# Shorter start and tail: first reorders moved to VectorE, a second transpose bank at the start, reordered first loads, and the top tower split into two column ranges

A Trainium2 kernel in raw Bass, reviewed for correctness before it was run.

## The reference

~~~python
import numpy as np
import jax
import jax.numpy as jnp
def _softmax(x, axis=-1):
    return jax.nn.softmax(x, axis=axis)
def _gelu(x):
    return jax.nn.gelu(x, approximate=True)
def _silu(x):
    return jax.nn.silu(x)
def _sigmoid(x):
    return jax.nn.sigmoid(x)
def _layernorm(x, axis=-1, eps=1e-05):
    m = jnp.mean(x, axis=axis, keepdims=True)
    v = jnp.var(x, axis=axis, keepdims=True)
    return (x - m) / jnp.sqrt(v + eps)
def _scatter_add(tgt, idx, src, axis=0):
    return tgt.at[idx].add(src)
def _segment_sum(src, seg, n):
    return jax.ops.segment_sum(src, seg, n)
kernel_name = 'mk_dlrm_tower_d1_rec_r8_ccd749'
def setup_inputs(seed: int=0):
    np.random.seed(seed)
    _w = jnp.asarray
    def _rec_inputs():
        import jax
        import jax.numpy as jnp
        _tk = jax.random.key(seed)
        dense_ctx = jax.random.normal(jax.random.fold_in(_tk, 190), (512, 16), jnp.float32)
        ids = jnp.stack([jax.random.randint(jax.random.fold_in(_tk, 200 + f), (512,), 0, v, jnp.int32) for f, v in enumerate([1250, 1250, 1000, 1000, 1000, 1000, 12500, 1250, 125000, 1000, 1250, 1250, 125000, 125000, 1000, 1250, 1250, 1250, 1000, 12500, 12500, 1000, 1250, 1000, 12500, 1250, 1250, 1000, 1000, 12500, 125000, 1000])], axis=1)
        tbl_0 = 0.05 * jax.random.normal(jax.random.fold_in(_tk, 500 + 0), (1250, 32), jnp.float32)
        tbl_1 = 0.05 * jax.random.normal(jax.random.fold_in(_tk, 500 + 1), (1250, 32), jnp.float32)
        tbl_2 = 0.05 * jax.random.normal(jax.random.fold_in(_tk, 500 + 2), (1000, 32), jnp.float32)
        tbl_3 = 0.05 * jax.random.normal(jax.random.fold_in(_tk, 500 + 3), (1000, 32), jnp.float32)
        tbl_4 = 0.05 * jax.random.normal(jax.random.fold_in(_tk, 500 + 4), (1000, 32), jnp.float32)
        tbl_5 = 0.05 * jax.random.normal(jax.random.fold_in(_tk, 500 + 5), (1000, 32), jnp.float32)
        tbl_6 = 0.05 * jax.random.normal(jax.random.fold_in(_tk, 500 + 6), (12500, 32), jnp.float32)
        tbl_7 = 0.05 * jax.random.normal(jax.random.fold_in(_tk, 500 + 7), (1250, 32), jnp.float32)
        tbl_8 = 0.05 * jax.random.normal(jax.random.fold_in(_tk, 500 + 8), (125000, 32), jnp.float32)
        tbl_9 = 0.05 * jax.random.normal(jax.random.fold_in(_tk, 500 + 9), (1000, 32), jnp.float32)
        tbl_10 = 0.05 * jax.random.normal(jax.random.fold_in(_tk, 500 + 10), (1250, 32), jnp.float32)
        tbl_11 = 0.05 * jax.random.normal(jax.random.fold_in(_tk, 500 + 11), (1250, 32), jnp.float32)
        tbl_12 = 0.05 * jax.random.normal(jax.random.fold_in(_tk, 500 + 12), (125000, 32), jnp.float32)
        tbl_13 = 0.05 * jax.random.normal(jax.random.fold_in(_tk, 500 + 13), (125000, 32), jnp.float32)
        tbl_14 = 0.05 * jax.random.normal(jax.random.fold_in(_tk, 500 + 14), (1000, 32), jnp.float32)
        tbl_15 = 0.05 * jax.random.normal(jax.random.fold_in(_tk, 500 + 15), (1250, 32), jnp.float32)
        tbl_16 = 0.05 * jax.random.normal(jax.random.fold_in(_tk, 500 + 16), (1250, 32), jnp.float32)
        tbl_17 = 0.05 * jax.random.normal(jax.random.fold_in(_tk, 500 + 17), (1250, 32), jnp.float32)
        tbl_18 = 0.05 * jax.random.normal(jax.random.fold_in(_tk, 500 + 18), (1000, 32), jnp.float32)
        tbl_19 = 0.05 * jax.random.normal(jax.random.fold_in(_tk, 500 + 19), (12500, 32), jnp.float32)
        tbl_20 = 0.05 * jax.random.normal(jax.random.fold_in(_tk, 500 + 20), (12500, 32), jnp.float32)
        tbl_21 = 0.05 * jax.random.normal(jax.random.fold_in(_tk, 500 + 21), (1000, 32), jnp.float32)
        tbl_22 = 0.05 * jax.random.normal(jax.random.fold_in(_tk, 500 + 22), (1250, 32), jnp.float32)
        tbl_23 = 0.05 * jax.random.normal(jax.random.fold_in(_tk, 500 + 23), (1000, 32), jnp.float32)
        tbl_24 = 0.05 * jax.random.normal(jax.random.fold_in(_tk, 500 + 24), (12500, 32), jnp.float32)
        tbl_25 = 0.05 * jax.random.normal(jax.random.fold_in(_tk, 500 + 25), (1250, 32), jnp.float32)
        tbl_26 = 0.05 * jax.random.normal(jax.random.fold_in(_tk, 500 + 26), (1250, 32), jnp.float32)
        tbl_27 = 0.05 * jax.random.normal(jax.random.fold_in(_tk, 500 + 27), (1000, 32), jnp.float32)
        tbl_28 = 0.05 * jax.random.normal(jax.random.fold_in(_tk, 500 + 28), (1000, 32), jnp.float32)
        tbl_29 = 0.05 * jax.random.normal(jax.random.fold_in(_tk, 500 + 29), (12500, 32), jnp.float32)
        tbl_30 = 0.05 * jax.random.normal(jax.random.fold_in(_tk, 500 + 30), (125000, 32), jnp.float32)
        tbl_31 = 0.05 * jax.random.normal(jax.random.fold_in(_tk, 500 + 31), (1000, 32), jnp.float32)
        _rk = jax.random.fold_in(_tk, 7)
        W_top1 = 0.0830455 * jax.random.normal(jax.random.fold_in(_tk, 801), (145, 512), jnp.float32)
        W_top2 = 0.0441942 * jax.random.normal(jax.random.fold_in(_tk, 802), (512, 256), jnp.float32)
        W_top3 = 0.0625 * jax.random.normal(jax.random.fold_in(_tk, 803), (256, 1), jnp.float32)
        b_top1 = jnp.zeros((512,), jnp.float32)
        b_top2 = jnp.zeros((256,), jnp.float32)
        return (dense_ctx, ids, tbl_0, tbl_1, tbl_2, tbl_3, tbl_4, tbl_5, tbl_6, tbl_7, tbl_8, tbl_9, tbl_10, tbl_11, tbl_12, tbl_13, tbl_14, tbl_15, tbl_16, tbl_17, tbl_18, tbl_19, tbl_20, tbl_21, tbl_22, tbl_23, tbl_24, tbl_25, tbl_26, tbl_27, tbl_28, tbl_29, tbl_30, tbl_31, W_top1, b_top1, W_top2, b_top2, W_top3)
    dense_ctx, ids, tbl_0, tbl_1, tbl_2, tbl_3, tbl_4, tbl_5, tbl_6, tbl_7, tbl_8, tbl_9, tbl_10, tbl_11, tbl_12, tbl_13, tbl_14, tbl_15, tbl_16, tbl_17, tbl_18, tbl_19, tbl_20, tbl_21, tbl_22, tbl_23, tbl_24, tbl_25, tbl_26, tbl_27, tbl_28, tbl_29, tbl_30, tbl_31, W_top1, b_top1, W_top2, b_top2, W_top3 = _rec_inputs()
    def _L0_rec_setup():
        import jax, jax.numpy as jnp
        import numpy as np
        def _cin(x, Ws, bs):
            B, F, D = x.shape
            h = x
            directs = []
            n_layers = len(Ws)
            for i, (W, b) in enumerate(zip(Ws, bs)):
                O = W.shape[0]
                H = h.shape[1]
                z = jnp.einsum('bhd,bmd,ohm->bod', h, x, W.reshape(O, H, F))
                z = jax.nn.relu(z + b[None, :, None])
                if i < n_layers - 1:
                    half = O // 2
                    h, direct = (z[:, :half, :], z[:, half:, :])
                else:
                    direct = z
                directs.append(direct)
            out = jnp.concatenate(directs, axis=1)
            return jnp.sum(out, axis=-1)
        key = jax.random.key(seed)
        ks = jax.random.split(key, 4)
        B, F, D = (256, 32, 32)
        x = jax.random.normal(ks[0], (B, F, D), dtype=jnp.float32)
        W0 = jax.random.normal(ks[1], (128, 32 * F), dtype=jnp.float32) * 0.05
        W1 = jax.random.normal(ks[2], (128, 64 * F), dtype=jnp.float32) * 0.05
        W2 = jax.random.normal(ks[3], (1, 64 * F), dtype=jnp.float32) * 0.05
        return {'x': x, 'W0': W0, 'b0': jnp.zeros((128,), jnp.float32), 'W1': W1, 'b1': jnp.zeros((128,), jnp.float32), 'W2': W2, 'b2': jnp.zeros((1,), jnp.float32)}
    _L0_rec_all = _L0_rec_setup()
    _L0_rec_in = {k: v for k, v in _L0_rec_all.items() if k in ('W0', 'b0', 'W1', 'b1', 'W2', 'b2')}
    del _L0_rec_all
    return {'dense_ctx': dense_ctx, 'ids': ids, 'tbl_0': tbl_0, 'tbl_1': tbl_1, 'tbl_2': tbl_2, 'tbl_3': tbl_3, 'tbl_4': tbl_4, 'tbl_5': tbl_5, 'tbl_6': tbl_6, 'tbl_7': tbl_7, 'tbl_8': tbl_8, 'tbl_9': tbl_9, 'tbl_10': tbl_10, 'tbl_11': tbl_11, 'tbl_12': tbl_12, 'tbl_13': tbl_13, 'tbl_14': tbl_14, 'tbl_15': tbl_15, 'tbl_16': tbl_16, 'tbl_17': tbl_17, 'tbl_18': tbl_18, 'tbl_19': tbl_19, 'tbl_20': tbl_20, 'tbl_21': tbl_21, 'tbl_22': tbl_22, 'tbl_23': tbl_23, 'tbl_24': tbl_24, 'tbl_25': tbl_25, 'tbl_26': tbl_26, 'tbl_27': tbl_27, 'tbl_28': tbl_28, 'tbl_29': tbl_29, 'tbl_30': tbl_30, 'tbl_31': tbl_31, 'W_top1': W_top1, 'b_top1': b_top1, 'W_top2': W_top2, 'b_top2': b_top2, 'W_top3': W_top3, 'L0_rec_W0': _L0_rec_in['W0'], 'L0_rec_b0': _L0_rec_in['b0'], 'L0_rec_W1': _L0_rec_in['W1'], 'L0_rec_b1': _L0_rec_in['b1'], 'L0_rec_W2': _L0_rec_in['W2'], 'L0_rec_b2': _L0_rec_in['b2']}
def reference(dense_ctx, ids, tbl_0, tbl_1, tbl_2, tbl_3, tbl_4, tbl_5, tbl_6, tbl_7, tbl_8, tbl_9, tbl_10, tbl_11, tbl_12, tbl_13, tbl_14, tbl_15, tbl_16, tbl_17, tbl_18, tbl_19, tbl_20, tbl_21, tbl_22, tbl_23, tbl_24, tbl_25, tbl_26, tbl_27, tbl_28, tbl_29, tbl_30, tbl_31, W_top1, b_top1, W_top2, b_top2, W_top3, L0_rec_W0, L0_rec_b0, L0_rec_W1, L0_rec_b1, L0_rec_W2, L0_rec_b2):
    import jax
    import jax.numpy as jnp
    def _L0_rec_ref(x, W0, b0, W1, b1, W2, b2):
        import jax, jax.numpy as jnp
        import numpy as np
        def _cin(x, Ws, bs):
            B, F, D = x.shape
            h = x
            directs = []
            n_layers = len(Ws)
            for i, (W, b) in enumerate(zip(Ws, bs)):
                O = W.shape[0]
                H = h.shape[1]
                z = jnp.einsum('bhd,bmd,ohm->bod', h, x, W.reshape(O, H, F))
                z = jax.nn.relu(z + b[None, :, None])
                if i < n_layers - 1:
                    half = O // 2
                    h, direct = (z[:, :half, :], z[:, half:, :])
                else:
                    direct = z
                directs.append(direct)
            out = jnp.concatenate(directs, axis=1)
            return jnp.sum(out, axis=-1)
        return _cin(x, (W0, W1, W2), (b0, b1, b2))
    e = jnp.stack([tbl_0[ids[:, 0]], tbl_1[ids[:, 1]], tbl_2[ids[:, 2]], tbl_3[ids[:, 3]], tbl_4[ids[:, 4]], tbl_5[ids[:, 5]], tbl_6[ids[:, 6]], tbl_7[ids[:, 7]], tbl_8[ids[:, 8]], tbl_9[ids[:, 9]], tbl_10[ids[:, 10]], tbl_11[ids[:, 11]], tbl_12[ids[:, 12]], tbl_13[ids[:, 13]], tbl_14[ids[:, 14]], tbl_15[ids[:, 15]], tbl_16[ids[:, 16]], tbl_17[ids[:, 17]], tbl_18[ids[:, 18]], tbl_19[ids[:, 19]], tbl_20[ids[:, 20]], tbl_21[ids[:, 21]], tbl_22[ids[:, 22]], tbl_23[ids[:, 23]], tbl_24[ids[:, 24]], tbl_25[ids[:, 25]], tbl_26[ids[:, 26]], tbl_27[ids[:, 27]], tbl_28[ids[:, 28]], tbl_29[ids[:, 29]], tbl_30[ids[:, 30]], tbl_31[ids[:, 31]]], axis=1)
    z = _L0_rec_ref(e, L0_rec_W0, L0_rec_b0, L0_rec_W1, L0_rec_b1, L0_rec_W2, L0_rec_b2)
    z = z.reshape(z.shape[0], -1)
    h = jnp.concatenate([z, dense_ctx], axis=1)
    h = jnp.maximum(h @ W_top1 + b_top1, 0.0)
    h = jnp.maximum(h @ W_top2 + b_top2, 0.0)
    y = h @ W_top3
    return y
_drawn_inputs = setup_inputs
def setup_inputs(seed=0):
    import zlib
    import numpy as np
    out = dict(_drawn_inputs(seed))
    spreads = {'b_top1': (0.0, 2.0),
     'b_top2': (0.0, 0.437),
     'L0_rec_b0': (0.0, 0.1),
     'L0_rec_b1': (0.0, 0.1)}
    factors = {'tbl_0': 8.0,
     'tbl_1': 8.0,
     'tbl_2': 8.0,
     'tbl_3': 8.0,
     'tbl_4': 8.0,
     'tbl_5': 8.0,
     'tbl_6': 8.0,
     'tbl_7': 8.0,
     'tbl_8': 8.0,
     'tbl_9': 8.0,
     'tbl_10': 8.0,
     'tbl_11': 8.0,
     'tbl_12': 8.0,
     'tbl_13': 8.0,
     'tbl_14': 8.0,
     'tbl_15': 8.0,
     'tbl_16': 8.0,
     'tbl_17': 8.0,
     'tbl_18': 8.0,
     'tbl_19': 8.0,
     'tbl_20': 8.0,
     'tbl_21': 8.0,
     'tbl_22': 8.0,
     'tbl_23': 8.0,
     'tbl_24': 8.0,
     'tbl_25': 8.0,
     'tbl_26': 8.0,
     'tbl_27': 8.0,
     'tbl_28': 8.0,
     'tbl_29': 8.0,
     'tbl_30': 8.0,
     'tbl_31': 8.0,
     'L0_rec_W0': 8.0,
     'L0_rec_W1': 3.576,
     'L0_rec_W2': 8.0,
     'dense_ctx': 3.491}
    for name, (base, spread) in spreads.items():
        noise = np.random.default_rng([zlib.crc32(name.encode()), seed]).standard_normal(out[name].shape)
        drawn = base * np.exp(spread * noise) if base else spread * noise
        out[name] = jnp.asarray(drawn.astype(out[name].dtype))
    for name, factor in factors.items():
        out[name] = (out[name] * factor).astype(out[name].dtype)
    return out
~~~

## The kernel before

This version passed the check below.

~~~python
from contextlib import ExitStack
import concourse.bass as bass
from concourse import mybir
F32 = mybir.dt.float32
F32R = mybir.dt.float32r
I32 = mybir.dt.int32
ALU = mybir.AluOpType
ACT = mybir.ActivationFunctionType
AX = mybir.AxisListType
B, F, D = 512, 32, 32
H = 64
O = 2 * H
NDENSE = 16
U1, U2 = 512, 256
P = 128
NT = B // P
DC = 8
KC = D // DC
NCH = NT * KC
C = P * DC
HC = C // 2
Q4 = C // 4
G4 = P // F
NS = F // G4
SLO = NS // 2
RING = 2
SRING = 2
PAIRS0 = SLO // 2
PAIRS1 = NS // 2
PAIRS = PAIRS0 + PAIRS1
XQR = 4
def build(nc, tables, ids, dense_t, w0a, w0b, w0r, w1, w2, bias_cin, b2, wt1a, wt1b, bt1, wt2, bt2, wt3,
          ident_in, ones_in, mask_in, y_out):
    scratch = nc.dram_tensor("x_fields", (NCH, 2 * F, C), F32).ap()
    with ExitStack() as ctx:
        def sb(name, shape, dt=F32):
            return ctx.enter_context(nc.sbuf_tensor(name, shape, dt))
        def ps(name, shape):
            return ctx.enter_context(nc.psum_tensor(name, shape, F32))
        def sem(name):
            return ctx.enter_context(nc.semaphore(name))
        ids_sb = sb("ids_sb", [P, F], I32)
        gathered = sb("gathered", [P, F, D])
        emb = sb("emb", [P, 2, DC, G4, F])
        x4 = sb("x4", [P, 2, C])
        xs_lo = sb("xs_lo", [P, 2, SLO, C])
        xs_hi = sb("xs_hi", [P, SLO, C])
        x16 = sb("x16", [F, 2, C])
        xq = sb("xq", [P, XQR, Q4])
        hid = sb("hid", [P, 2, 2, C])
        prod = sb("prod", [P, RING, 2, C])
        raw = sb("raw", [P, 2, C])
        part_hi = sb("part_hi", [P, SRING, 2, C], F32R)
        part_lo = sb("part_lo", [P, SRING, 2, C], F32R)
        prod16 = sb("prod16", [2 * F, HC])
        direct = sb("direct", [P, 2, C])
        h1 = sb("h1", [P, C])
        qprod = sb("qprod", [P, Q4])
        z2 = sb("z2", [4, KC, Q4])
        dsum = sb("dsum", [P, KC, P])
        z2sum = sb("z2sum", [4, F])
        feat = sb("feat", [P, B])
        feat_small = sb("feat_small", [4 + NDENSE, B])
        hid1 = x4[:].rearrange("p s (i b) -> p (s i) b", b=B)
        hid2 = hid[:, 0, 0, :].rearrange("p (i b) -> p i b", b=B)
        y_sb = sb("y_sb", [P, NT])
        w0_sb = sb("w0_sb", [P, SLO, O])
        w0b_sb = raw[:, 0, 0:SLO * O].rearrange("p (t o) -> p t o", o=O)
        w0r_sb = sb("w0r_sb", [2 * F, O])
        w1_sb = sb("w1_sb", [P, NS, O])
        w1_hi = sb("w1_hi", [P, NS, O], F32R)
        w1_lo = sb("w1_lo", [P, NS, O], F32R)
        w1b_sb = hid[:, 0, 0, :].rearrange("p (t o) -> p t o", o=O)
        w2_sb = sb("w2_sb", [P, F])
        bias_sb = sb("bias_sb", [P, 2])
        b2_sb = sb("b2_sb", [4, 1])
        wt1a_sb = sb("wt1a_sb", [P, U1])
        wt1b_sb = sb("wt1b_sb", [4 + NDENSE, U1])
        bt1_sb = sb("bt1_sb", [P, U1 // P])
        wt2_sb = sb("wt2_sb", [P, U1 // P, U2])
        bt2_sb = sb("bt2_sb", [P, U2 // P])
        wt3_sb = sb("wt3_sb", [P, U2 // P])
        ident = sb("ident", [P, P])
        ones = sb("ones", [P, 4])
        mask = sb("mask", [4, 4, F])
        z0_ps = ps("z0_ps", [P, 2, HC])
        z1_ps = ps("z1_ps", [P, 2, HC])
        t_ps = ps("t_ps", [P, DC // 2, P])
        q_ps = ps("q_ps", [P, 512])
        s_ps = ps("s_ps", [P, 512])
        s_w = sem("w_loaded")
        s_ids = sem("ids_loaded")
        s_gather = sem("rows_gathered")
        s_emb = sem("emb_ready")
        s_t = sem("transposed")
        s_x4 = sem("x4_ready")
        s_store = [sem(f"x_stored{i}") for i in range(2)]
        s_lo = [sem(f"lo_loaded{i}") for i in range(2)]
        s_hi = sem("hi_loaded")
        s_x16 = [sem(f"x16_loaded{i}") for i in range(2)]
        s_xq = [sem(f"xq_loaded{i}") for i in range(XQR)]
        s_fold = sem("w0_folded")
        s_prod = sem("prod_ready")
        s_used = sem("prod_used")
        s_raw = sem("raw_ready")
        s_part_hi = sem("part_hi_ready")
        s_part_lo = sem("part_lo_ready")
        s_parts_used = sem("parts_used")
        s_p16 = sem("prod16_ready")
        s_p16u = sem("prod16_used")
        s_hid = sem("hid_ready")
        s_z0e = sem("z0_copied")
        s_z1e = sem("z1_copied")
        s_q = sem("q_ready")
        s_qp = sem("qprod_ready")
        s_s = sem("s_ready")
        s_z2 = sem("z2_ready")
        s_dsum = sem("dsum_ready")
        s_z2s = sem("z2sum_ready")
        s_feat = sem("feat_ready")
        s_m1 = sem("tower1_ready")
        s_m1e = sem("tower1_copied")
        s_m2 = sem("tower2_ready")
        s_m2e = sem("tower2_copied")
        s_y = sem("y_ready")
        s_ye = sem("y_copied")
        s_out = sem("y_stored")
        s_apart = sem("waits_apart")
        def pairs0(g, r, i):
            return i if isinstance(g, int) and KC * g + r == 0 else PAIRS * (KC * g + r - 1) + PAIRS0 + i
        def pairs1(g, r, i):
            last = isinstance(g, int) and KC * g + r == NCH - 1
            return PAIRS * (KC * g + r) + PAIRS0 + i + (0 if last else PAIRS0)
        def ring0(g, r, i):
            return (pairs0(0, r, i) if isinstance(g, int) and g == 0 else PAIRS * (r - 1) + PAIRS0 + i) % RING
        def ring1(g, r, i):
            return (pairs1(g, r, i) if isinstance(g, int) else pairs1(0, r, i)) % RING
        def wait_apart(eng, semaphore, value):
            eng.wait_ge(semaphore, value)
            eng.sem_inc(s_apart, 1)
        block = ctx.enter_context(nc.Block())
        def stages(eng, stage):
            stage(0, 0)
            stage(0, 1)
            with eng.Fori(0, NT - 1) as g:
                for r in range(2, 2 + KC):
                    stage(g, r)
            stage(NT - 1, 2)
            stage(NT - 1, 3)
        def after(g, r):
            last = isinstance(g, int) and g == NT - 1
            return not (isinstance(g, int) and g == 0 and r == 0), not (last and r == 3), not last
        @block.gpsimd
        def _(pool):
            def gather(g, first):
                pool.dma_start(ids_sb[:], ids[bass.ds(g, 1), :, :].rearrange("t p f -> (t p) f")).then_inc(s_ids, 16)
                wait_apart(pool, s_ids, 16 * (g + 1))
                if not first:
                    wait_apart(pool, s_emb, KC * g)
                for f in range(F):
                    pool.indirect_dma_start(
                        out=gathered[:, f, :], out_offset=None, in_=tables[f],
                        in_offset=bass.IndirectOffsetOnAxis(ap=ids_sb[:, f:f + 1], axis=0),
                    ).then_inc(s_gather, 16)
                wait_apart(pool, s_gather, 16 * F * (g + 1))
                for k in range(KC):
                    if not first or k >= 2:
                        wait_apart(pool, s_t, 2 * (KC * g + k - 1))
                    src = gathered[:, :, DC * k:DC * k + DC].rearrange("p f d -> p d f")
                    pool.tensor_copy(emb[:, k % 2, :, :, :],
                                     src.unsqueeze(2).broadcast_to([P, DC, G4, F])).then_inc(s_emb, 1)
            gather(0, True)
            with pool.Fori(1, NT) as g:
                gather(g, False)
        @block.sync
        def _(sp):
            def shifted(c, at, tiles):
                row = scratch[bass.ds(c, 1), at:at + 1, 0:1]
                return bass.AP(row.tensor, row.offset, [[C, F], [G4 * C, tiles], [1, C]],
                               runtime_checks=row.runtime_checks)
            def spread(g, k):
                c = KC * g + k
                p = k % 2
                first = isinstance(g, int)
                wait_apart(sp, s_x4, 2 * (c + 1))
                rows = scratch[bass.ds(c, 1), :, :].rearrange("a m n -> (a m) n")
                sp.dma_start(rows, x4[0:2 * F, p, :]).then_inc(s_store[p], 16)
                wait_apart(sp, s_store[p], 16 * ((KC // 2) * g + k // 2 + 1))
                if not first or k >= 2:
                    wait_apart(sp, s_prod, pairs1(g, k - 2, PAIRS1 // 2))
                for q in range(G4):
                    sp.dma_start(xs_lo[F * q:F * q + F, p, :, :], shifted(c, q, SLO)).then_inc(s_lo[p], 16)
                if not first or k >= 2:
                    wait_apart(sp, s_p16, 2 * (c - 1))
                sp.dma_start(x16[:, p, :], rows[F // 2:F // 2 + F, :]).then_inc(s_x16[p], 16)
                if first and k == 0:
                    spread_hi(0, 0)
                if not first:
                    wait_apart(sp, s_qp, c - 3)
                for j in range(4):
                    sp.dma_start(xq[F * j:F * j + F, k, :], rows[0:F, Q4 * j:Q4 * j + Q4]).then_inc(s_xq[k], 16)
                if not first or k >= 2:
                    spread_hi(g, k - 1)
            def spread_hi(g, r):
                c = KC * g + r
                if not isinstance(g, int) or c > 0:
                    wait_apart(sp, s_prod, pairs1(g, r - 1, PAIRS1))
                for q in range(G4):
                    sp.dma_start(xs_hi[F * q:F * q + F, :, :], shifted(c, G4 * SLO + q, SLO)).then_inc(s_hi, 16)
            for k in range(KC):
                spread(0, k)
            with sp.Fori(1, NT) as g:
                for k in range(KC):
                    spread(g, k)
            spread_hi(NT - 1, KC - 1)
            sp.wait_ge(s_ye, 1)
            sp.dma_start(y_out.rearrange("(p t) o -> p (t o)", t=NT), y_sb[:]).then_inc(s_out, 16)
            sp.wait_ge(s_out, 16)
        @block.scalar
        def _(act):
            loads = [(ident[:], ident_in), (w0_sb[:], w0a), (w0b_sb, w0b), (w0r_sb[:], w0r),
                     (bias_sb[:], bias_cin), (w1_sb[:], w1[:, 0, :, :]), (w1b_sb, w1[:, 1, :, :]), (w2_sb[H:P, :], w2), (b2_sb[:], b2),
                     (ones[:], ones_in), (mask[:], mask_in), (feat_small[4:4 + NDENSE, :], dense_t),
                     (wt1a_sb[:], wt1a), (wt1b_sb[:], wt1b), (bt1_sb[:], bt1), (wt2_sb[:], wt2),
                     (bt2_sb[:], bt2), (wt3_sb[:], wt3)]
            for dst, src in loads:
                act.dma_start(dst, src).then_inc(s_w, 16)
            def copy_x(g, r, half):
                c = KC * g + r
                act.wait_ge(s_t, 2 * c + half + 1)
                if half == 0 and not (isinstance(g, int) and g == 0 and r < 2):
                    act.wait_ge(s_p16, 2 * (c - 1))
                    act.wait_ge(s_store[r % 2], 16 * ((KC // 2) * g + r // 2))
                dst = x4[:, r % 2, :].rearrange("p (b d) -> p b d", d=DC)
                nc.scalar.activation(dst[:, :, half * DC // 2:(half + 1) * DC // 2],
                                     t_ps[:].rearrange("p d b -> p b d"), ACT.Copy).then_inc(s_x4, 1)
            def round_part(g, r, i):
                n = PAIRS1 * (KC * g + r) + i
                act.wait_ge(s_raw, n + 1)
                if not isinstance(n, int) or n >= SRING:
                    act.wait_ge(s_parts_used, n - SRING + 1)
                nc.scalar.activation(part_hi[:, i % SRING, :, :], raw[:], ACT.Copy).then_inc(s_part_hi, 1)
            def copy_z0(g, r, rounds):
                c = KC * g + r
                s = r % 2
                act.wait_ge(s_p16u, c + 1)
                if not (isinstance(g, int) and g == 0 and r < 2):
                    act.wait_ge(s_prod, pairs1(g, r - 2, PAIRS1))
                z = z0_ps[:].rearrange("p h n -> p (h n)")
                def relu(out, lo, n):
                    return nc.scalar.activation(out, z[lo:lo + n, :], ACT.Relu, bias=bias_sb[lo:lo + n, 0:1])
                relu(hid[0:H, s, 0, :], 0, H)
                relu(hid[H:P, s, 0, :], 0, H)
                if rounds:
                    round_part(g, r - 1, 1)
                for q in range(G4):
                    last = relu(hid[F * q:F * q + F, s, 1, :], F * ((q + 1) % 2), F)
                last.then_inc(s_hid, 1)
                if not (isinstance(g, int) and g == 0 and r < 2):
                    act.wait_ge(s_dsum, c - 1)
                relu(direct[H:P, s, :], H, H).then_inc(s_z0e, 1)
            def copy_z1(g, r):
                c = KC * g + r
                act.wait_ge(s_parts_used, PAIRS1 * (c + 1))
                z = z1_ps[:].rearrange("p h n -> p (h n)")
                nc.scalar.activation(direct[0:H, r % 2, :], z[0:H, :], ACT.Relu, bias=bias_sb[0:H, 1:2])
                if after(g, r)[0]:
                    act.wait_ge(s_q, c)
                nc.scalar.activation(h1[H:P, :], z[H:P, :], ACT.Relu, bias=bias_sb[H:P, 1:2]).then_inc(s_z1e, 1)
            def copy_z2(g, r):
                c = KC * g + r
                act.wait_ge(s_s, c + 1)
                if r % KC == 0 and not (isinstance(g, int) and g == 0 and r == 0):
                    act.wait_ge(s_z2s, g + r // KC)
                nc.scalar.activation(z2[:, r % KC, :], s_ps[0:4, 0:Q4], ACT.Relu,
                                     bias=b2_sb[:, 0:1]).then_inc(s_z2, 1)
            def stage(g, r):
                before, next1, next2 = after(g, r)
                round_part(g, r, 0)
                if next2:
                    copy_x(g, r + 2, 0)
                if next1:
                    copy_z0(g, r + 1, True)
                else:
                    round_part(g, r, 1)
                if next2:
                    copy_x(g, r + 2, 1)
                for i in range(2, PAIRS1):
                    round_part(g, r, i)
                if before:
                    copy_z2(g, r - 1)
                copy_z1(g, r)
            act.wait_ge(s_w, 16 * len(loads))
            for r in range(2):
                copy_x(0, r, 0)
                copy_x(0, r, 1)
            copy_z0(0, 0, False)
            stages(act, stage)
            copy_z2(NT - 1, KC - 1)
            for i in range(U1 // P):
                act.wait_ge(s_m1, i + 1)
                bank = (z0_ps, z1_ps)[i // 2][:, i % 2, :]
                nc.scalar.activation(hid1[:, i, :], bank, ACT.Relu, bias=bt1_sb[:, i:i + 1]).then_inc(s_m1e, 1)
            for i in range(U2 // P):
                act.wait_ge(s_m2, i + 1)
                bank = (t_ps[:].rearrange("p d b -> p (d b)"), q_ps[:])[i]
                nc.scalar.activation(hid2[:, i, :], bank, ACT.Relu, bias=bt2_sb[:, i:i + 1]).then_inc(s_m2e, 1)
            act.wait_ge(s_y, 1)
            nc.scalar.activation(y_sb[:], s_ps[:, 0:NT], ACT.Copy).then_inc(s_ye, 1)
        @block.vector
        def _(dve):
            dve.wait_ge(s_w, 16 * 18)
            for at in ((slice(F, 2 * F), slice(0, 1)), (slice(2 * F, P), slice(0, 1)), (slice(0, P), slice(1, SLO))):
                dve.tensor_tensor(w0_sb[at[0], at[1], :], w0_sb[at[0], at[1], :], w0b_sb[at[0], at[1], :],
                                  ALU.add).then_inc(s_fold, 1)
            dve.tensor_copy(w1_hi[:], w1b_sb).then_inc(s_fold, 1)
            dve.wait_ge(s_fold, 4)
            dve.tensor_tensor(w1_lo[:], w1b_sb, w1_hi[:], ALU.subtract).then_inc(s_fold, 1)
            def pair(n, to, x0, x1):
                if not isinstance(n, int) or n >= RING:
                    dve.wait_ge(s_used, n - RING + 1)
                dve.tensor_tensor(prod[:, to, :, :], x0.unsqueeze(1).broadcast_to([P, 2, C]), x1,
                                  ALU.mult).then_inc(s_prod, 1)
            def layer0(g, r):
                c = KC * g + r
                s = r % 2
                dve.wait_ge(s_x4, 2 * (c + 1))
                dve.wait_ge(s_lo[s], 16 * G4 * ((KC // 2) * g + r // 2 + 1))
                for i in range(PAIRS0):
                    pair(pairs0(g, r, i), ring0(g, r, i), x4[:, s, :], xs_lo[:, s, 2 * i:2 * i + 2, :])
                dve.wait_ge(s_x16[s], 16 * ((KC // 2) * g + r // 2 + 1))
                if not (isinstance(g, int) and g == 0 and r == 0):
                    dve.wait_ge(s_p16u, c)
                for j in range(2):
                    last = dve.tensor_tensor(prod16[F * j:F * j + F, :], x4[0:F, s, HC * j:HC * j + HC],
                                             x16[:, s, HC * j:HC * j + HC], ALU.mult)
                    last.then_inc(s_p16, 1)
            def layer1(g, r, i, between=None):
                c = KC * g + r
                s = r % 2
                n = PAIRS1 * c + i
                if i == 0:
                    dve.wait_ge(s_hid, c + 1)
                if i == PAIRS1 // 2:
                    dve.wait_ge(s_hi, 16 * G4 * (c + 1))
                t = 2 * i
                xs = xs_lo[:, s, t:t + 2, :] if t < SLO else xs_hi[:, t - SLO:t - SLO + 2, :]
                if not isinstance(n, int) or n > 0:
                    dve.wait_ge(s_part_lo, n)
                dve.tensor_tensor(raw[:], hid[:, s, 1, :].unsqueeze(1).broadcast_to([P, 2, C]), xs,
                                  ALU.mult).then_inc(s_raw, 1)
                pair(pairs1(g, r, i), ring1(g, r, i), hid[:, s, 0, :], xs)
                if between:
                    between(g, r - 1)
                dve.wait_ge(s_part_hi, n + 1)
                if not isinstance(n, int) or n >= SRING:
                    dve.wait_ge(s_parts_used, n - SRING + 1)
                dve.tensor_tensor(part_lo[:, i % SRING, :, :], raw[:], part_hi[:, i % SRING, :, :],
                                  ALU.subtract).then_inc(s_part_lo, 1)
            def sum_direct(g, r):
                c = KC * g + r
                dve.wait_ge(s_z1e, c + 1)
                k = r % KC
                dve.tensor_reduce(dsum[:, k, :], direct[:, r % 2, :].rearrange("p (b d) -> p b d", d=DC),
                                  AX.X, ALU.add).then_inc(s_dsum, 1)
                if k == KC - 1:
                    dve.wait_ge(s_dsum, c + 1)
                    gb = g + r // KC
                    dve.tensor_reduce(feat[:, bass.ts(gb, P)], dsum[:].rearrange("p k b -> p b k"),
                                      AX.X, ALU.add).then_inc(s_feat, 1)
            def layer2(g, r):
                c = KC * g + r
                dve.wait_ge(s_q, c + 1)
                dve.wait_ge(s_xq[r % KC], 64 * (g + r // KC + 1))
                if not (isinstance(g, int) and g == 0 and r == 0):
                    dve.wait_ge(s_s, c)
                dve.tensor_tensor(qprod[:], q_ps[:, 0:Q4], xq[:, r % KC, :], ALU.mult).then_inc(s_qp, 1)
            def sum_z2(g, r):
                gb = g + r // KC
                dve.wait_ge(s_z2, KC * (gb + 1))
                dve.tensor_reduce(z2sum[:], z2[:].rearrange("p k (b d) -> p b k d", d=DC),
                                  AX.XY, ALU.add).then_inc(s_z2s, 1)
                dve.wait_ge(s_z2s, gb + 1)
                dve.tensor_tensor(feat_small[0:4, bass.ts(gb, P)].rearrange("p (j b) -> p j b", j=4),
                                  z2sum[:].unsqueeze(1).broadcast_to([4, 4, F]), mask[:],
                                  ALU.mult).then_inc(s_feat, 1)
            def stage(g, r):
                before, next1, _ = after(g, r)
                if next1:
                    layer0(g, r + 1)
                for i in range(PAIRS1):
                    layer1(g, r, i, {1: sum_direct, 2: layer2}.get(i) if before else None)
                    if i == 1 and (r - 2) % KC == KC - 1 and not (isinstance(g, int) and g == 0):
                        sum_z2(g, r - 2)
            layer0(0, 0)
            stages(dve, stage)
            sum_direct(NT - 1, KC - 1)
            layer2(NT - 1, KC - 1)
            sum_z2(NT - 1, KC - 1)
        @block.tensor
        def _(pe):
            def transposes(g, r, half):
                c = KC * g + r
                pe.wait_ge(s_emb, c + 1)
                if half or not (isinstance(g, int) and g == 0 and r == 0):
                    pe.wait_ge(s_x4, 2 * c + half)
                for i in range(DC // 2):
                    last = pe.transpose(t_ps[:, i, :], emb[:, r % 2, half * DC // 2 + i, :, :].rearrange("p q f -> p (q f)"),
                                        ident[:])
                last.then_inc(s_t, 1)
            def matmuls(n, at, out, weights, start, stop):
                pe.wait_ge(s_prod, n + 1)
                for j in range(2):
                    for half in range(2):
                        last = pe.matmul(out[:, half, :], weights[j],
                                         prod[:, at, j, HC * half:HC * half + HC],
                                         start=start and j == 0, stop=stop and j == 1)
                last.then_inc(s_used, 1)
                return last
            def matmuls_parts(g, r, i):
                pe.wait_ge(s_part_lo, PAIRS1 * (KC * g + r) + i + 1)
                for j in range(2):
                    for w, p in ((w1_hi, part_hi), (w1_hi, part_lo), (w1_lo, part_hi)):
                        for half in range(2):
                            last = pe.matmul(z1_ps[:, half, :], w[:, 2 * i + j, :],
                                             p[:, i % SRING, j, HC * half:HC * half + HC], start=False,
                                             stop=i == PAIRS1 - 1 and j == 1 and w is w1_lo)
                last.then_inc(s_parts_used, 1)
            def layer0(g, r):
                c = KC * g + r
                if not (isinstance(g, int) and g == 0 and r == 0):
                    pe.wait_ge(s_z0e, c)
                for i in range(PAIRS0):
                    matmuls(pairs0(g, r, i), ring0(g, r, i), z0_ps, [w0_sb[:, 2 * i + j, :] for j in range(2)], i == 0, False)
                pe.wait_ge(s_p16, 2 * (c + 1))
                for half in range(2):
                    rows = slice(F * half, F * half + F)
                    last = pe.matmul(z0_ps[:, half, :], w0r_sb[rows, :], prod16[rows, :],
                                     start=False, stop=True)
                last.then_inc(s_p16u, 1)
            def layer2_q(g, r):
                c = KC * g + r
                pe.wait_ge(s_z1e, c + 1)
                if not (isinstance(g, int) and g == 0 and r == 0):
                    wait_apart(pe, s_qp, c)
                for j in range(4):
                    last = pe.matmul(q_ps[F * j:F * j + F, 0:Q4], w2_sb[H:P, :], h1[H:P, Q4 * j:Q4 * j + Q4],
                                     start=True, stop=True)
                last.then_inc(s_q, 1)
            def layer2_sum(g, r):
                c = KC * g + r
                pe.wait_ge(s_qp, c + 1)
                if not (isinstance(g, int) and g == 0 and r == 0):
                    pe.wait_ge(s_z2, c)
                pe.matmul(s_ps[0:4, 0:Q4], ones[:], qprod[:], start=True, stop=True).then_inc(s_s, 1)
            def stage(g, r):
                before, next1, next2 = after(g, r)
                if next2:
                    transposes(g, r + 2, 0)
                if next1:
                    layer0(g, r + 1)
                if next2:
                    transposes(g, r + 2, 1)
                c = KC * g + r
                if before:
                    pe.wait_ge(s_z1e, c)
                for i in range(PAIRS1):
                    matmuls(pairs1(g, r, i), ring1(g, r, i), z1_ps, [w1_sb[:, 2 * i + j, :] for j in range(2)],
                            i == 0, False)
                    if i == 1 and before:
                        layer2_q(g, r - 1)
                    if i == 3 and before:
                        layer2_sum(g, r - 1)
                    matmuls_parts(g, r, i)
            pe.wait_ge(s_w, 16 * 18)
            pe.wait_ge(s_fold, 5)
            for r in range(2):
                transposes(0, r, 0)
                transposes(0, r, 1)
            layer0(0, 0)
            stages(pe, stage)
            layer2_q(NT - 1, KC - 1)
            layer2_sum(NT - 1, KC - 1)
            pe.wait_ge(s_feat, 2 * NT)
            pe.wait_ge(s_z0e, NCH)
            for i in range(U1 // P):
                bank = (z0_ps, z1_ps)[i // 2][:, i % 2, :]
                pe.matmul(bank, wt1a_sb[:, P * i:P * i + P], feat[:], start=True, stop=False)
                pe.matmul(bank, wt1b_sb[:, P * i:P * i + P], feat_small[:], start=False, stop=True).then_inc(s_m1, 1)
            for i in range(U2 // P):
                bank = (t_ps[:].rearrange("p d b -> p (d b)"), q_ps[:])[i]
                for k in range(U1 // P):
                    if i == 0:
                        pe.wait_ge(s_m1e, k + 1)
                    last = pe.matmul(bank, wt2_sb[:, k, P * i:P * i + P], hid1[:, k, :],
                                     start=(k == 0), stop=(k == U1 // P - 1))
                last.then_inc(s_m2, 1)
            pe.wait_ge(s_m2e, U2 // P)
            for t in range(NT):
                for k in range(U2 // P):
                    last = pe.matmul(s_ps[:, t:t + 1], hid2[:, k, P * t:P * t + P], wt3_sb[:, k:k + 1],
                                     start=(k == 0), stop=(k == U2 // P - 1))
            last.then_inc(s_y, 1)
def kernel(**inputs):
    import numpy as np
    import concourse.bacc as bacc
    from concourse.bass_utils import run_bass_kernel_spmd
    a = {k: np.asarray(v) for k, v in inputs.items()}
    l = np.arange(F)
    q = np.arange(G4)[:, None]
    w0 = a["L0_rec_W0"].reshape(O, F, F)
    m = (l + q + G4 * np.arange(NS)[:, None, None]) % F
    mo = m[:SLO].transpose(1, 2, 0)
    ll = np.broadcast_to(l[None, :, None], mo.shape)
    w0a = w0[:, ll, mo].transpose(1, 2, 3, 0).reshape(P, SLO, O)
    w0b = w0[:, mo, ll].transpose(1, 2, 3, 0).reshape(P, SLO, O)
    w0r = w0[:, l, (l + F // 2) % F].T
    w1 = a["L0_rec_W1"].reshape(O, H, F)
    order = np.r_[H:O, 0:H]
    mm = np.broadcast_to(m.transpose(1, 2, 0)[..., None], (G4, F, NS, 2))
    hh = F * ((q[:, :, None, None] + np.arange(2)) % 2) + l[None, :, None, None]
    w1t = w1[order][:, np.broadcast_to(hh, mm.shape), mm].transpose(1, 2, 4, 3, 0).reshape(P, 2, NS, O)
    wt1 = a["W_top1"]
    arrays = {
        "ids": a["ids"].reshape(P, NT, F).transpose(1, 0, 2),
        "dense_t": a["dense_ctx"].reshape(P, NT, NDENSE).transpose(2, 1, 0).reshape(NDENSE, B),
        "w0a": w0a, "w0b": w0b, "w0r": np.concatenate([w0r, w0r]), "w1": w1t,
        "w2": a["L0_rec_W2"].reshape(H, F),
        "bias_cin": np.stack([a["L0_rec_b0"], a["L0_rec_b1"][order]], axis=1),
        "b2": np.repeat(a["L0_rec_b2"].reshape(1, 1), 4, axis=0),
        "wt1a": wt1[order], "wt1b": np.concatenate([np.repeat(wt1[O:O + 1], 4, axis=0), wt1[O + 1:]]),
        "bt1": a["b_top1"].reshape(U1 // P, P).T,
        "wt2": a["W_top2"].reshape(U1 // P, P, U2).transpose(1, 0, 2),
        "bt2": a["b_top2"].reshape(U2 // P, P).T, "wt3": a["W_top3"].reshape(U2 // P, P).T,
        "ident": np.eye(P, dtype=np.float32),
        "ones": np.repeat(np.eye(4, dtype=np.float32), F, axis=0),
        "mask": np.repeat(np.eye(4, dtype=np.float32), F, axis=1).reshape(4, 4, F),
    }
    arrays = {k: np.ascontiguousarray(v) for k, v in arrays.items()}
    tables = {f"tbl_{f}": a[f"tbl_{f}"] for f in range(F)}
    nc = bacc.Bacc("TRN2", target_bir_lowering=False, num_devices=1)
    def dram(name, x):
        return nc.dram_tensor(f"in_{name}", x.shape, mybir.dt.from_np(x.dtype), kind="ExternalInput").ap()
    tabs = [dram(k, v) for k, v in tables.items()]
    args = [dram(k, v) for k, v in arrays.items()]
    y = nc.dram_tensor("out_y", (B, 1), F32, kind="ExternalOutput").ap()
    build(nc, tabs, *args, y)
    feeds = {f"in_{k}": v for k, v in {**tables, **arrays}.items()}
    r = run_bass_kernel_spmd(nc, [feeds], core_ids=[0])
    return r.results[0]["out_y"]
~~~

## The change

The change trims the serial parts at both ends of the kernel. At the start, VectorE reorders the first two chunks, the second transpose half of those chunks goes to the idle `q_ps` bank, the activation table is touched early, and chunk 1's loads go out ahead of chunk 0's late-needed ones. At the end, the top tower runs first on the three batch blocks that are already finished (columns 0 to 384) while the last block's interaction sums drain, then on the last 128 columns. ScalarE also rounds the last chunk's first part before it evacuates the previous chunk's layer-1 sums.

~~~diff
--- before.py
+++ after.py
@@ -124,8 +124,9 @@
         s_m2e = sem("tower2_copied")
         s_y = sem("y_ready")
         s_ye = sem("y_copied")
         s_out = sem("y_stored")
+        s_table = sem("table_loaded")
         s_apart = sem("waits_apart")
         def pairs0(g, r, i):
             return i if isinstance(g, int) and KC * g + r == 0 else PAIRS * (KC * g + r - 1) + PAIRS0 + i
         def pairs1(g, r, i):
@@ -134,8 +135,20 @@
         def ring0(g, r, i):
             return (pairs0(0, r, i) if isinstance(g, int) and g == 0 else PAIRS * (r - 1) + PAIRS0 + i) % RING
         def ring1(g, r, i):
             return (pairs1(g, r, i) if isinstance(g, int) else pairs1(0, r, i)) % RING
+        TB = [(0, B - P), (B - P, B)]
+        def bank1(i):
+            return (z0_ps, z1_ps)[i // 2][:, i % 2, :]
+        def bank2(i):
+            return (t_ps[:].rearrange("p d b -> p (d b)"), q_ps[:])[i]
+        def reorder(eng, k):
+            src = gathered[:, :, DC * k:DC * k + DC].rearrange("p f d -> p d f")
+            eng.tensor_copy(emb[:, k % 2, :, :, :],
+                            src.unsqueeze(2).broadcast_to([P, DC, G4, F])).then_inc(s_emb, 1)
+        def t_bank(g, r, half):
+            first = isinstance(g, int) and g == 0 and r < 2
+            return q_ps[:].rearrange("p (d b) -> p d b", b=P) if first and half else t_ps[:]
         def wait_apart(eng, semaphore, value):
             eng.wait_ge(semaphore, value)
             eng.sem_inc(s_apart, 1)
         block = ctx.enter_context(nc.Block())
@@ -162,14 +175,13 @@
                         out=gathered[:, f, :], out_offset=None, in_=tables[f],
                         in_offset=bass.IndirectOffsetOnAxis(ap=ids_sb[:, f:f + 1], axis=0),
                     ).then_inc(s_gather, 16)
                 wait_apart(pool, s_gather, 16 * F * (g + 1))
-                for k in range(KC):
-                    if not first or k >= 2:
-                        wait_apart(pool, s_t, 2 * (KC * g + k - 1))
-                    src = gathered[:, :, DC * k:DC * k + DC].rearrange("p f d -> p d f")
-                    pool.tensor_copy(emb[:, k % 2, :, :, :],
-                                     src.unsqueeze(2).broadcast_to([P, DC, G4, F])).then_inc(s_emb, 1)
+                if first:
+                    wait_apart(pool, s_emb, 2)
+                for k in range(2 if first else 0, KC):
+                    wait_apart(pool, s_t, 2 * (KC * g + k - 1))
+                    reorder(pool, k)
             gather(0, True)
             with pool.Fori(1, NT) as g:
                 gather(g, False)
         @block.sync
@@ -193,15 +205,22 @@
                 if not first or k >= 2:
                     wait_apart(sp, s_p16, 2 * (c - 1))
                 sp.dma_start(x16[:, p, :], rows[F // 2:F // 2 + F, :]).then_inc(s_x16[p], 16)
                 if first and k == 0:
+                    return
+                if first and k == 1:
                     spread_hi(0, 0)
-                if not first:
+                    spread_q(0, 0)
+                spread_q(g, k)
+                if not first or k >= 2:
+                    spread_hi(g, k - 1)
+            def spread_q(g, k):
+                c = KC * g + k
+                rows = scratch[bass.ds(c, 1), :, :].rearrange("a m n -> (a m) n")
+                if not isinstance(g, int):
                     wait_apart(sp, s_qp, c - 3)
                 for j in range(4):
                     sp.dma_start(xq[F * j:F * j + F, k, :], rows[0:F, Q4 * j:Q4 * j + Q4]).then_inc(s_xq[k], 16)
-                if not first or k >= 2:
-                    spread_hi(g, k - 1)
             def spread_hi(g, r):
                 c = KC * g + r
                 if not isinstance(g, int) or c > 0:
                     wait_apart(sp, s_prod, pairs1(g, r - 1, PAIRS1))
@@ -232,9 +251,9 @@
                     act.wait_ge(s_p16, 2 * (c - 1))
                     act.wait_ge(s_store[r % 2], 16 * ((KC // 2) * g + r // 2))
                 dst = x4[:, r % 2, :].rearrange("p (b d) -> p b d", d=DC)
                 nc.scalar.activation(dst[:, :, half * DC // 2:(half + 1) * DC // 2],
-                                     t_ps[:].rearrange("p d b -> p b d"), ACT.Copy).then_inc(s_x4, 1)
+                                     t_bank(g, r, half).rearrange("p d b -> p b d"), ACT.Copy).then_inc(s_x4, 1)
             def round_part(g, r, i):
                 n = PAIRS1 * (KC * g + r) + i
                 act.wait_ge(s_raw, n + 1)
                 if not isinstance(n, int) or n >= SRING:
@@ -275,9 +294,10 @@
                 nc.scalar.activation(z2[:, r % KC, :], s_ps[0:4, 0:Q4], ACT.Relu,
                                      bias=b2_sb[:, 0:1]).then_inc(s_z2, 1)
             def stage(g, r):
                 before, next1, next2 = after(g, r)
-                round_part(g, r, 0)
+                if next1:
+                    round_part(g, r, 0)
                 if next2:
                     copy_x(g, r + 2, 0)
                 if next1:
                     copy_z0(g, r + 1, True)
@@ -288,24 +308,28 @@
                 for i in range(2, PAIRS1):
                     round_part(g, r, i)
                 if before:
                     copy_z2(g, r - 1)
+                if next1 and not next2:
+                    round_part(g, r + 1, 0)
                 copy_z1(g, r)
             act.wait_ge(s_w, 16 * len(loads))
+            nc.scalar.activation(y_sb[:, 0:1], bias_sb[:, 0:1], ACT.Relu).then_inc(s_table, 1)
             for r in range(2):
                 copy_x(0, r, 0)
                 copy_x(0, r, 1)
             copy_z0(0, 0, False)
             stages(act, stage)
+            def copy_tower(n, src, dst, b, width, bias, ready, copied):
+                for i in range(width // P):
+                    act.wait_ge(ready, width // P * n + i + 1)
+                    nc.scalar.activation(dst[:, i, b[0]:b[1]], src(i)[:, b[0]:b[1]], ACT.Relu,
+                                         bias=bias[:, i:i + 1]).then_inc(copied, 1)
+            copy_tower(0, bank1, hid1, TB[0], U1, bt1_sb, s_m1, s_m1e)
             copy_z2(NT - 1, KC - 1)
-            for i in range(U1 // P):
-                act.wait_ge(s_m1, i + 1)
-                bank = (z0_ps, z1_ps)[i // 2][:, i % 2, :]
-                nc.scalar.activation(hid1[:, i, :], bank, ACT.Relu, bias=bt1_sb[:, i:i + 1]).then_inc(s_m1e, 1)
-            for i in range(U2 // P):
-                act.wait_ge(s_m2, i + 1)
-                bank = (t_ps[:].rearrange("p d b -> p (d b)"), q_ps[:])[i]
-                nc.scalar.activation(hid2[:, i, :], bank, ACT.Relu, bias=bt2_sb[:, i:i + 1]).then_inc(s_m2e, 1)
+            copy_tower(0, bank2, hid2, TB[0], U2, bt2_sb, s_m2, s_m2e)
+            copy_tower(1, bank1, hid1, TB[1], U1, bt1_sb, s_m1, s_m1e)
+            copy_tower(1, bank2, hid2, TB[1], U2, bt2_sb, s_m2, s_m2e)
             act.wait_ge(s_y, 1)
             nc.scalar.activation(y_sb[:], s_ps[:, 0:NT], ACT.Copy).then_inc(s_ye, 1)
         @block.vector
         def _(dve):
@@ -315,8 +339,11 @@
                                   ALU.add).then_inc(s_fold, 1)
             dve.tensor_copy(w1_hi[:], w1b_sb).then_inc(s_fold, 1)
             dve.wait_ge(s_fold, 4)
             dve.tensor_tensor(w1_lo[:], w1b_sb, w1_hi[:], ALU.subtract).then_inc(s_fold, 1)
+            dve.wait_ge(s_gather, 16 * F)
+            for k in range(2):
+                reorder(dve, k)
             def pair(n, to, x0, x1):
                 if not isinstance(n, int) or n >= RING:
                     dve.wait_ge(s_used, n - RING + 1)
                 dve.tensor_tensor(prod[:, to, :, :], x0.unsqueeze(1).broadcast_to([P, 2, C]), x1,
@@ -401,12 +428,13 @@
         def _(pe):
             def transposes(g, r, half):
                 c = KC * g + r
                 pe.wait_ge(s_emb, c + 1)
-                if half or not (isinstance(g, int) and g == 0 and r == 0):
-                    pe.wait_ge(s_x4, 2 * c + half)
+                two_banks = isinstance(g, int) and g == 0 and r < 2
+                if not (two_banks and r == 0):
+                    pe.wait_ge(s_x4, 2 * c + half - (1 if two_banks else 0))
                 for i in range(DC // 2):
-                    last = pe.transpose(t_ps[:, i, :], emb[:, r % 2, half * DC // 2 + i, :, :].rearrange("p q f -> p (q f)"),
+                    last = pe.transpose(t_bank(g, r, half)[:, i, :], emb[:, r % 2, half * DC // 2 + i, :, :].rearrange("p q f -> p (q f)"),
                                         ident[:])
                 last.then_inc(s_t, 1)
             def matmuls(n, at, out, weights, start, stop):
                 pe.wait_ge(s_prod, n + 1)
@@ -478,30 +506,52 @@
                 transposes(0, r, 0)
                 transposes(0, r, 1)
             layer0(0, 0)
             stages(pe, stage)
+            def tower1(n, i):
+                lo, hi = TB[n]
+                if n:
+                    pe.wait_ge(s_m1e, U1 // P)
+                pe.matmul(bank1(i)[:, lo:hi], wt1a_sb[:, P * i:P * i + P], feat[:, lo:hi],
+                          start=True, stop=False)
+                pe.wait_ge(s_feat, 2 * hi // P)
+                pe.matmul(bank1(i)[:, lo:hi], wt1b_sb[:, P * i:P * i + P], feat_small[:, lo:hi],
+                          start=False, stop=True).then_inc(s_m1, 1)
+            def tower2(n):
+                lo, hi = TB[n]
+                if n:
+                    pe.wait_ge(s_m2e, U2 // P)
+                for i in range(U2 // P):
+                    for k in range(U1 // P):
+                        if i == 0:
+                            pe.wait_ge(s_m1e, U1 // P * n + k + 1)
+                        last = pe.matmul(bank2(i)[:, lo:hi], wt2_sb[:, k, P * i:P * i + P], hid1[:, k, lo:hi],
+                                         start=(k == 0), stop=(k == U1 // P - 1))
+                    last.then_inc(s_m2, 1)
+            def tower3(n):
+                lo, hi = TB[n]
+                pe.wait_ge(s_m2e, U2 // P * (n + 1))
+                for t in range(lo // P, hi // P):
+                    for k in range(U2 // P):
+                        last = pe.matmul(s_ps[:, t:t + 1], hid2[:, k, P * t:P * t + P], wt3_sb[:, k:k + 1],
+                                         start=(k == 0), stop=(k == U2 // P - 1))
+                return last
+            pe.wait_ge(s_z0e, NCH)
+            pe.wait_ge(s_feat, 2 * (NT - 1))
+            tower1(0, 0)
+            tower1(0, 1)
             layer2_q(NT - 1, KC - 1)
+            tower1(0, 2)
+            tower1(0, 3)
             layer2_sum(NT - 1, KC - 1)
-            pe.wait_ge(s_feat, 2 * NT)
-            pe.wait_ge(s_z0e, NCH)
+            tower2(0)
+            pe.wait_ge(s_feat, 2 * NT - 1)
             for i in range(U1 // P):
-                bank = (z0_ps, z1_ps)[i // 2][:, i % 2, :]
-                pe.matmul(bank, wt1a_sb[:, P * i:P * i + P], feat[:], start=True, stop=False)
-                pe.matmul(bank, wt1b_sb[:, P * i:P * i + P], feat_small[:], start=False, stop=True).then_inc(s_m1, 1)
-            for i in range(U2 // P):
-                bank = (t_ps[:].rearrange("p d b -> p (d b)"), q_ps[:])[i]
-                for k in range(U1 // P):
-                    if i == 0:
-                        pe.wait_ge(s_m1e, k + 1)
-                    last = pe.matmul(bank, wt2_sb[:, k, P * i:P * i + P], hid1[:, k, :],
-                                     start=(k == 0), stop=(k == U1 // P - 1))
-                last.then_inc(s_m2, 1)
-            pe.wait_ge(s_m2e, U2 // P)
-            for t in range(NT):
-                for k in range(U2 // P):
-                    last = pe.matmul(s_ps[:, t:t + 1], hid2[:, k, P * t:P * t + P], wt3_sb[:, k:k + 1],
-                                     start=(k == 0), stop=(k == U2 // P - 1))
-            last.then_inc(s_y, 1)
+                tower1(1, i)
+            pe.wait_ge(s_z2, NCH)
+            tower3(0)
+            tower2(1)
+            tower3(1).then_inc(s_y, 1)
 def kernel(**inputs):
     import numpy as np
     import concourse.bacc as bacc
     from concourse.bass_utils import run_bass_kernel_spmd
~~~

## The check

The check is the build for the chip, then a run in the instruction-level simulator with its race detector on. The run must end, and the outputs must be finite and agree with the reference within bounds. The ways it can end:

A. it passes
B. a data race: two accesses to the same memory (SBUF, PSUM or DRAM) that nothing orders, a PSUM bank conflict among them
C. a semaphore race: a wait that different increments can meet, or an increment or clear that is not ordered with a wait and can change what the wait sees
D. deadlock or hang: instructions wait on each other for ever, whether the build finds the cycle, the simulator stops, or the run times out
E. NaN or inf turns up in an output or on the way
F. wrong values: finite, but they differ from the reference by more than the check allows
G. a read of memory that was never written or still holds another tile's data, or an access out of bounds
H. the build refuses the kernel: no space, an operand or instruction that the hardware rules do not allow, or a check of the builder such as low-precision accumulation
I. the chip stops the program with an error

## The review, before the run

**Shared `s_emb`.** VectorE now makes increments 1 and 2, and GpSimd makes the rest. GpSimd runs `wait_apart(pool, s_emb, 2)` before its first own increment, so the sequence is totally ordered. PE's waits `c + 1` keep their meaning.
- VectorE reads `gathered` after `s_gather >= 512`, the full count of 32 DMAs.
- The next gather overwrites `gathered` only after `s_emb >= 4`, which follows both VectorE reads.
- GpSimd rewrites `emb` slot 0 (k=2) after `s_t >= 2`, and slot 1 after `s_t >= 4`.

**Two transpose banks.** `t_bank` picks `q_ps` only for g=0, r<2, half 1, and both `transposes` and `copy_x` use it.
- Chunk 0 needs no wait, since both banks are fresh.
- Chunk 1 waits for `s_x4 >= 1` (`t_ps` read) and `>= 2` (`q_ps` read).
- Chunk 2 waits for `>= 4`, so `q_ps` is drained before `layer2_q(0, 0)` writes it.
- PE and ScalarE are never in one bank together. The Trainium skill's "PSUM — Partial Sum Buffer" makes that the rule.

**SP order.** `spread(0, 0)` returns early. `spread(0, 1)` then issues `spread_hi(0, 0)`, `spread_q(0, 0)` and `spread_q(0, 1)`. None of these waits on work that needs `xs_hi`, and `s_x4 >= 4` comes from the ScalarE prologue. The loads that give `s_hi >= 64` and `s_xq[0] >= 64` are still issued before `spread(0, 2)`. Later trips keep `s_qp >= c - 3`.

**Moved `round_part`.** Only `stage(3, 2)` has `next1 and not next2`. It runs part n=60, and `stage(3, 3)` skips it, so each part runs once.
- It needs `s_raw >= 61` and `s_parts_used >= 59`.
- VectorE reaches raw 60 through `s_hid >= 16` (given earlier in that stage) and its own `s_part_lo >= 60`.
- Neither needs `copy_z1` of chunk 14, so there is no cycle. `sum_direct` for chunk 14 comes only at i=1.

**Tail counts.** `s_feat` rises as d0, z0, d1, z1, d2, z2, d3, z3. So 6 covers columns 0:384 of both `feat` and `feat_small`; 7 covers the last `feat` block; 8 covers the last `feat_small` block.
- `s_m1` and `s_m1e` reach 8. `s_m2` and `s_m2e` reach 4. The offsets `width // P * n + i + 1` match.
- `tower1(0, 0)` and `tower1(0, 1)` use z0 banks after `s_z0e >= 16`. `tower1(0, 2)` and `tower1(0, 3)` use z1 banks after `layer2_q` waited for `s_z1e >= 16`.
- `tower2(0)` writes `q_ps` after `layer2_sum` waited for `s_qp >= 16`.
- `tower3(0)` writes `s_ps` after `s_z2 >= 16`.

**Tail cycle check.** ScalarE does four tower copies before `copy_z2` of chunk 15. PE issues all four `tower1(0, i)` before `layer2_sum`, and none needs that copy. `tower1(1, i)` needs `s_feat >= 8`, which needs that `copy_z2`; it precedes every ScalarE wait on the second range.

**Second range in the same banks.** `start=True` on columns 384:512 clears written bits for the whole bank but not data, as the same skill page states. The first range is already closed and copied (`s_m1e >= 4`, `s_m2e >= 2`). In `s_ps`, columns 0:3 are complete when column 3 starts, as in the old code.

**Aliased buffers.** `hid1` lies over `x4`; all readers end before `s_p16u >= 16`, which ScalarE has waited for. `hid2` lies over `hid` slot 0, last read for chunk 14, before raw 60. The two column ranges are disjoint.

**Table touch.** The early write to `y_sb[:, 0:1]` reads loaded `bias_sb`. The final write stands behind `act.wait_ge(s_y, 1)`, and PE gives `s_y` only after its wait for `s_m2e >= 4`, which counts ScalarE activations later than the early write, so the two writes are ordered. Its default-zero bias on a Relu is new here but ordinary.

**Numerics.** The reorder is an fp32 copy, and the tower sums keep their contraction order.

Least trusted: the two-engine `s_emb`, and next the interleaved tail; the lines quoted close both.

A 87%, B 4%, C 3%, D 2%, E 0.5%, F 1%, G 1%, H 1%, I 0.5%

Forecast: A

## The result

The version passed the check.

## An earlier try

An earlier version of this change failed with a semaphore race:

~~~text
SemaphoreRace: Pool (I-155) increments semaphore 103:emb_ready from 2 to 3 and is not ordered after PE (I-1772)'s wait for it >= 2, which can be met by DVE (I-1201) (incremented it to 2) and also by this update: on hardware the wait may pass after either.
~~~

From that version to this one:

~~~diff
--- before.py
+++ after.py
@@ -176,6 +176,8 @@
                         in_offset=bass.IndirectOffsetOnAxis(ap=ids_sb[:, f:f + 1], axis=0),
                     ).then_inc(s_gather, 16)
                 wait_apart(pool, s_gather, 16 * F * (g + 1))
+                if first:
+                    wait_apart(pool, s_emb, 2)
                 for k in range(2 if first else 0, KC):
                     wait_apart(pool, s_t, 2 * (KC * g + k - 1))
                     reorder(pool, k)
@@ -427,8 +429,9 @@
             def transposes(g, r, half):
                 c = KC * g + r
                 pe.wait_ge(s_emb, c + 1)
-                if half or not (isinstance(g, int) and g == 0 and r == 0):
-                    pe.wait_ge(s_x4, 2 * c + half - (1 if isinstance(g, int) and g == 0 and r < 2 else 0))
+                two_banks = isinstance(g, int) and g == 0 and r < 2
+                if not (two_banks and r == 0):
+                    pe.wait_ge(s_x4, 2 * c + half - (1 if two_banks else 0))
                 for i in range(DC // 2):
                     last = pe.transpose(t_bank(g, r, half)[:, i, :], emb[:, r % 2, half * DC // 2 + i, :, :].rearrange("p q f -> p (q f)"),
                                         ident[:])
~~~

## Which parts matter

Each of these was run through the same check:

- the change without its part at lines 166 to 198 (from `for k in range(KC):`) of the kernel before: failed with a data race ("RaceCondition: Single-core race (core 0) / WRITE(emb) without proper synchronization with prior op WRITE(emb) which is DVE instruction #6, but this WRITE is only synchronized with DVE instructions through #0. / Prior Instruction I-1104 : DVE TensorCopy wait:S[rows_gathered]>=512 out=[dt.float32@emb_set:[[2048, 128], [1, 1024]]] in=[dt.float32@gathered_set:[[1024, 128], [1, 8], [0, 4], [32, 32]]]  update:S[emb_ready]++1")
- the change without its part at lines 299 to 319 (from `copy_z2(NT - 1, KC - 1)`) of the kernel before: deadlocked ("DeadlockException: Deadlock detected! / simulate(): machine quiescent with 33 timeline(s) still parked — deadlock: /   core 0 I-1190: parked on SemWait { wait: SyncWait { sync_type: semaphore, id: 105, ant_name: Some("x4_ready"), wait_mode: sem_ge_imm, wait_value: Some(2), wait_reg: None }, receive_overhead_ns: 11 }")
- the change without its part at lines 405 to 503 (from `if half or not (isinstance(g, int) and g == 0 and r == 0):`) of the kernel before: read memory that it had not written, or went out of bounds ("RuntimeError: Attempt to read data for psum tensor q_ps (id: 4) accessed memory that's uninitialized")

## Why

The riskiest place is `s_emb`, which two engines now increment. VectorE makes counts 1 and 2 in `reorder(dve, k)`, and GpSimd makes the rest.

The earlier try shows what broke. GpSimd's first reorder (k=2) waits for `s_t >= 2*(0 + 2 - 1) = 2`. PE reaches that after both halves of chunk 0, which need only `s_emb >= 1`. PE's wait for `s_emb >= 2` stands later, in `transposes(0, 1, 0)`. GpSimd could therefore supply the second count in place of VectorE, and PE could read `emb` slot 1 before it was written. The tool said so: "the wait may pass after either".

The line `wait_apart(pool, s_emb, 2)` closes this. GpSimd now increments only from 2 upward, so only VectorE can meet PE's waits for 1 and 2. The other difference from that try drops a wait for `s_x4 >= 0` at chunk 0, half 1; the error does not mention it, and no run separates the two.

**Who writes `emb` slots 0 and 1.** `range(2 if first else 0, KC)` takes chunks 0 and 1 of the first block away from GpSimd. The run without the part at lines 166 to 198 gave both engines those chunks and failed with "WRITE(emb) without proper synchronization". By line count that part also reaches into `spread`, but the message is about `emb`.

**The new wait needs its producer.** In code order, GpSimd waits for `s_emb >= 2` before its first own `reorder`. VectorE's two reorders stand after the `w1_lo` subtraction and before `layer0(0, 0)`.
- By line count, the part at 299 to 319 holds VectorE's reorders as well as ScalarE's tail. Without it nobody makes count 1.
- PE then stops at its first transpose, ScalarE gets no `s_t`, and waits for `s_x4 >= 2` stay parked; the message prints one of them.
- SP's first `spread` and VectorE's `layer0(0, 0)` both ask for that value. The message does not say which engine is I-1190.

**The second transpose bank.** Writer and reader must choose the same bank, so both call `t_bank(g, r, half)`. With PE's part left out, PE wrote only `t_ps` while `copy_x` read `q_ps`, and the read failed as uninitialized. For chunk 1 PE waits for `s_x4 >= 1` and `>= 2`, one for each bank's previous reader. Chunk 2 waits for 4, so `q_ps` is drained before `layer2_q(0, 0)`.

**The moved `round_part`.** Only `stage(3, 2)` has `next1 and not next2`. It runs part 60 there, and `stage(3, 3)` skips it, so the count stays one per part. Part 60 needs `s_raw >= 61` and `s_parts_used >= 59`, and neither depends on the `copy_z1` that now follows it. Running it in both stages would have added an extra `s_part_hi` count (not run).

**The split tower.** Columns 0 to 384 need `s_feat >= 6`; the last 128 need 7 for `feat` and 8 for `feat_small`.
- The banks are used again after `s_m1e >= 4` and `s_m2e >= 2`.
- `s_ps` is used again after `s_z2 >= 16`.
- PE issues all four `tower1(0, i)` and then `layer2_sum`, while ScalarE does four tower copies and then `copy_z2`, so the orders agree.
- A `start=True` on the last columns clears written bits across the bank but leaves data, as the Trainium skill's "PSUM — Partial Sum Buffer" states. The first range is already closed.

The evidence does not settle the tail piece by piece. All three left-out runs failed at the start of the kernel, so the tower order and the moved `round_part` rest on the code and the one pass. Nothing shown measures whether the change saves time.

## On a chip

No run on a chip is shown. That the finished columns survive a later `start=True` in the same bank rests on the skill page on PSUM, which reports it as measured on trn2. That the semaphores order the new sharing of `emb` and `q_ps` rests on the code and the simulator's race detector.

## The review in hindsight

The forecast was right. The deciding step was the first one: "GpSimd runs `wait_apart(pool, s_emb, 2)` before its first own increment, so the sequence is totally ordered." The earlier try failed at exactly this point without that line, and the review named `s_emb` as the place that deserves the least trust.

The bank check also matched the runs: "both `transposes` and `copy_x` use it" is what the run without PE's part broke.

One step is thin. The review did not say why the existing wait on `s_t` was not enough. Counting would have shown it: `s_t >= 2` needs only `s_emb >= 1`, so it leaves VectorE's second increment open. The conclusion does not change. The review's tail checks agree with the pass, but no left-out run reached them.

## What to carry to other kernels

When work moves to a second engine that increments the same semaphore, check every wait whose value either engine could supply. Make the later engine wait for the earlier one's last count before its own first increment; a wait on some downstream semaphore may need fewer counts than it seems. When a buffer's bank is chosen by a condition, have the writer and the reader call the same function. Work handed from one engine to another must be removed from the first and added to the second together: one half alone gave a data race, the other a deadlock.
